# A change to a kernel

A Trainium2 kernel in raw Bass. Each change is traced through the code before it is run; then its result is given, and at the end why.

## The inputs

From the reference program:

~~~python
kernel_name = 'mk_conv_preact_d2_conv_nchw512_d53f94'
~~~

The reference program's inputs, by name, type and shape:

~~~text
x: float32 [2, 512, 64, 64]
L0_conv_ln_w: float32 [512]
L0_conv_ln_b: float32 [512]
L0_conv_in_proj_w: float32 [2048, 512]
L0_conv_conv_w: float32 [1024, 4]
L0_conv_conv_b: float32 [1024]
L0_conv_x_proj_w: float32 [64, 1024]
L0_conv_dt_proj_w: float32 [1024, 32]
L0_conv_dt_proj_b: float32 [1024]
L0_conv_A_log: float32 [1024, 16]
L0_conv_D_skip: float32 [1024]
L0_conv_out_proj_w: float32 [512, 1024]
L1_conv_w_qkv: float32 [1536, 512]
L1_conv_w_out: float32 [512, 512]
L1_conv_b_out: float32 [512]
~~~

## The kernel

This version passes the check below. Parts that the changes do not touch are left out, as marked.

~~~python
import concourse.bass as bass
from concourse import mybir
from concourse.alu_op_type import AluOpType
from contextlib import ExitStack
FP32 = mybir.dt.float32
FP32R = mybir.dt.float32r
ALU = mybir.AluOpType
ACT = mybir.ActivationFunctionType
AX = mybir.AxisListType
P = 128
BATCH, DIM, TOKENS = 2, 512, 4096
CT = DIM // P
T = 512
CB = TOKENS // T
CHUNKS = BATCH * CB
INNER, STATE, TAPS, RANK = 1024, 16, 4, 32
JT = INNER // P
STEPS = JT * STATE
# ... lines 19 to 38 stand in the diff
    engine.wait_ge(sem, value)
def group_coefficients(nc, ctx, block, name, stats, tiles, per_tile, averages, psum, scale, bias):
    mv = ctx.enter_context(nc.sbuf_tensor(f"{name}_mean_var", [P, tiles, 2], FP32))
# ... lines 42 to 84 left out
        act.activation(scale, scale, ACT.Exp, scale=-0.5).then_inc(a_step, 1)
    return vector, tensor, scalar
def mamba_and_linear_attention(nc, x, ln_w, ln_b, in_proj, conv_w, conv_b, x_proj, dt_proj, dt_b, a_log, d_skip,
# ... lines 88 to 92 left out
    bc_d = nc.dram_tensor("b_and_c_rows", [2 * STATE, T], FP32).ap()
    outer = ExitStack()
    with outer:
        def sb(name, shape, stack=outer, dtype=FP32):
            return stack.enter_context(nc.sbuf_tensor(name, shape, dtype))
        def sem(name):
            return outer.enter_context(nc.semaphore(name))
        identity = sb("identity", [P, P])
        averages = sb("averages", [P, P])
        x2_stats = sb("x2_stats", [P, CT, CHUNKS, 6])
        layer0 = ExitStack()
        with layer0:
            w_in = sb("w_in", [P, CT, 2 * INNER], layer0)
            w_out = sb("w_out", [P, JT, DIM], layer0)
            w_x = sb("w_x", [P, JT, P], layer0)
            w_dt = sb("w_dt", [3 * RANK, INNER], layer0, FP32R)
# ... lines 109 to 114 left out
            neg_a = sb("neg_a", [P, JT, STATE], layer0)
            channel_mean = sb("channel_mean", [P, P], layer0)
            eps = sb("eps", [P, 1], layer0)
            keep_now = sb("keep_now", [P, 2], layer0)
            units = sb("units", [P, 2], layer0)
            one, minus_one = units[:, 0:1], units[:, 1:2]
# ... lines 121 to 127 stand in the diff
            raw = sb("raw", [P, T + TAPS - 1], layer0)
            zs = sb("zs", [P, T], layer0)
            halo = sb("halo", [P, JT, TAPS - 1], layer0)
            carry = sb("carry", [P, STEPS], layer0)
# ... lines 132 to 147 stand in the diff
            weights_in = sem("weights_in")
            xin_stage = [sem(f"x_stage{i}") for i in range(2)]
            stats_done = sem("stats_done")
            consts = sem("consts")
            halved = sem("halved")
            dt_high = sem("dt_high")
            a_exp = sem("a_exp")
# ... lines 155 to 161 stand in the diff
                block = setup.enter_context(nc.Block())
                gc_vector, gc_tensor, gc_scalar = group_coefficients(
                    nc, setup, block, "gn0", lambda i: first_stats[:, i, :], BATCH * CT, CB, averages[:, :], pa,
                    gn_scale[:, :], gn_bias[:, :])
                @block.sync
                def _(sp):
                    x_rows = x.rearrange("b (ct p) l -> (b ct) p l", p=P)
                    sp.dma_start(w_in[:, :, :], in_proj.rearrange("(ct p) n -> p ct n", p=P)).then_inc(w_in_loaded, 16)
# ... lines 170 to 231 left out
                def _(act):
                    act.wait_ge(weights_in, 16 * n_weights)
# ... lines 234 to 239 stand in the diff
            mean_mm = sem("mean_mm")
            centered = sem("centered")
# ... lines 242 to 244 left out
            newton = sem("newton")
            scaled = sem("scaled")
            xn_ready = sem("xn_ready")
            in_mm = sem("in_mm")
# ... lines 249 to 253 left out
            xs_ready = sem("xs_ready")
            x_mm = sem("x_mm")
# ... lines 256 to 262 stand in the diff
            sp_step = sem("sp_step")
            sp_rest = sem("sp_rest")
            sp_ln = sem("sp_ln")
            sp_sum = sem("sp_sum")
            delta_ready = sem("delta_ready")
            z_mm = sem("z_mm")
# ... lines 269 to 274 stand in the diff
            hc_ready = sem("hc_ready")
            n_summed = sem("n_summed")
            y_skip = sem("y_skip")
            gated = sem("gated")
            out_mm = sem("out_mm")
            res_loaded = [sem(f"res_loaded{i}") for i in range(2)]
            x2_ready = sem("x2_ready")
            x2_stat = sem("x2_stat")
            x2_stored = [sem(f"x2_stored{i}") for i in range(2)]
            def settle(engine, fence):
                engine.sem_inc(fence, 1)
# ... lines 286 to 294 left out
            with ExitStack() as main:
                block = main.enter_context(nc.Block())
                def sync_chunk(sp, c, scan, front, project):
                    f = c + 1
                    if project:
                        o = c - 1
                        for ct in range(CT + 2):
# ... lines 302 to 306 left out
                            if ct >= 1 and ct - 1 < CT:
                                k = ct - 1
                                sp.wait_ge(x2_stat, CT * o + k + 1)
                                settle(sp, sp_fence)
# ... lines 311 to 329 stand in the diff
                        for n in range(STATE):
                            tile, slot = JT * c + j, STATE * j + n
                            step = STEPS * c + slot
                            if front and slot == 0:
                                wait(act, z_mm, JT * c)
                                settle(act, act_fence)
                                act.dma_start(xn[:, f % 2, :, :], x_v[f // CB, f % CB]).then_inc(x_loaded, 16)
                            if front and slot in NORM:
# ... lines 338 to 342 left out
                                act.activation(xn[:, f % 2, ct, :], xn[:, f % 2, ct, :], ACT.Identity,
                                               scale=gn_scale[:, bass.ds(k, 1)],
                                               bias=gn_bias[:, bass.ds(k, 1)]).then_inc(gn_applied, 1)
                            if front and slot in SQUARE:
                                if slot == SQUARE[0]:
# ... lines 348 to 353 stand in the diff
                                    act.activation(sq[:, ct % 2, :], xn[:, f % 2, ct, :],
                                                   ACT.Square).then_inc(squared, 1)
                            if front and slot == RSTD:
                                act.wait_ge(var_mm, CT * (f + 1))
                                act.activation(sq[:, 0, :], pa[:, :], ACT.Ln, bias=eps[:, 0:1]).then_inc(rstd_guess, 1)
                                act.wait_ge(rstd_guess, 2 * f + 1)
                                act.activation(sq[:, 0, :], sq[:, 0, :], ACT.Exp,
                                               scale=-0.5).then_inc(rstd_guess, 1)
                            if front and AFFINE <= slot < AFFINE + CT:
                                ct = slot - AFFINE
                                if ct == 0:
                                    act.wait_ge(scaled, f + 1)
                                    settle(act, act_fence)
                                act.activation(xn[:, f % 2, ct, :], xn[:, f % 2, ct, :], ACT.Identity,
# ... lines 368 to 374 stand in the diff
                                    act.activation(raw[:, 0:TAPS - 1], halo[:, t, :], ACT.Copy).then_inc(raw_ready, 1)
                                    act.wait_ge(raw_ready, JT * f + t + 1)
                                    act.activation(halo[:, t, :], in_ps[t % 2][:, T - 3:T], ACT.Copy,
                                                   scale=keep_now[:, 1:2]).then_inc(halo_saved, 1)
                                    act.wait_ge(halo_saved, JT * f + t + 1)
# ... lines 380 to 386 stand in the diff
                                    act.activation(xs[:, f % 2, t, :], in_ps[t % 2][:, :], ACT.Tanh).then_inc(tanh_x, 1)
                            if front and slot == DBL:
                                act.wait_ge(x_mm, f + 1)
                                wait(act, dt_mm, JT * f)
                                wait(act, bc_stored, 16 * f)
                                act.activation(bc_rows, pa[3 * RANK:, :], ACT.Copy)
# ... lines 393 to 419 stand in the diff
                                act.activation(zs[:, :], pb[:, :], ACT.Tanh).then_inc(tanh_z, 1)
                            if scan and n > 0 or (j > 0 and scan):
                                prev = step - 1
                                col = STATE * j + n - 1
                                act.wait_ge(h_ready, prev + 1)
                                act.activation(carry[:, col:col + 1], hs[:, (n - 1) % H_RING, T - 1:T], ACT.Copy,
                                               scale=keep_now[:, 0:1]).then_inc(carried, 1)
                            if scan and j == 0 and n == 0 and not (isinstance(c, int) and c == 0):
                                act.wait_ge(h_ready, step)
                                act.activation(carry[:, STEPS - 1:STEPS], hs[:, H_RING - 1, T - 1:T], ACT.Copy,
                                               scale=keep_now[:, 0:1]).then_inc(carried, 1)
                            if (scan or front) and j == 0 and n == 0:
                                wait(act, carried, STEPS * c)
                                wait(act, halo_saved, JT * f)
                                act.activation(keep_now[:, :], keep[:, bass.ds(c + 1, 2)], ACT.Copy).then_inc(keep_set, 1)
                                act.wait_ge(keep_set, c + 2)
                            target = slot + 2
                            if scan if target < STEPS else front:
# ... lines 438 to 446 stand in the diff
                        for n in range(STATE):
                            tile, slot = JT * c + j, STATE * j + n
                            step = STEPS * c + slot
                            if front and slot == CENTER:
                                dve.wait_ge(mean_mm, f + 1)
                                dve.tensor_tensor(xn[:, f % 2, :, :], xn[:, f % 2, :, :],
                                                  pa[:, :].unsqueeze(1).broadcast_to([P, CT, T]),
                                                  ALU.subtract).then_inc(centered, 1)
                            if front and slot == NEWTON:
# ... lines 456 to 461 left out
                                dve.tensor_scalar(sq[:, 1, :], sq[:, 1, :], -0.5, 1.5, ALU.mult,
                                                  ALU.add).then_inc(newton, 1)
                                dve.wait_ge(newton, 4 * f + 3)
                                dve.tensor_tensor(sq[:, 0, :], sq[:, 0, :], sq[:, 1, :], ALU.mult).then_inc(newton, 1)
                            if front and slot == SCALE:
                                dve.wait_ge(newton, 4 * f + 4)
                                dve.tensor_tensor(xn[:, f % 2, :, :], xn[:, f % 2, :, :],
# ... lines 469 to 475 stand in the diff
                                        wait(dve, conv_step, k + s - 1)
                                        w = w_conv[:, t, TAPS - 1 - s:TAPS - s]
# ... lines 478 to 484 stand in the diff
                                                             ALU.mult).then_inc(xs_ready, 1)
                            if front and slot == DT_SPLIT:
                                dve.wait_ge(dbl_ready, f + 1)
                                mid = slice(RANK, 2 * RANK)
                                dve.tensor_tensor(dt_rows[mid, :], pa[mid, :], dt_rows[mid, :],
                                                  ALU.subtract).then_inc(dt_split, 1)
                            if scan and n == Z_SILU:
                                dve.wait_ge(tanh_z, tile + 1)
                                dve.scalar_tensor_tensor(zs[:, :], zs[:, :], 1.0, pb[:, :], ALU.add,
# ... lines 494 to 502 stand in the diff
                                dve.wait_ge(out_mm, CT * o + ct + 1)
                                dve.wait_ge(res_loaded[ct % 2], 16 * (2 * o + ct // 2 + 1))
                                dve.tensor_tensor(xres[:, ct % 2, :], out_ps[ct][:, :], xres[:, ct % 2, :],
                                                  ALU.add).then_inc(x2_ready, 1)
# ... lines 507 to 534 stand in the diff
                    for j in range(JT):
# ... lines 536 to 565 stand in the diff
                    for j in range(JT):
# ... lines 567 to 577 stand in the diff
                                    mm.then_inc(mean_mm, 1)
                            if front and slot in VARIANCE:
                                ct = VARIANCE.index(slot)
                                pe.wait_ge(squared, CT * f + ct + 1)
# ... lines 582 to 601 stand in the diff
                                    pe.wait_ge(xs_ready, JT * (f + 1) - 1)
                                for t in (2 * k, 2 * k + 1):
                                    pe.wait_ge(xs_ready, JT * f + t + 1)
                                    mm = pe.matmul(pa[:, :], w_x[:, t, :], xs[:, f % 2, t, :], start=t == 0,
# ... lines 606 to 655 stand in the diff
                        sp.sem_inc(x2_stored[i], 16)
# ... lines 657 to 1031 left out
~~~

## The check

Each version is built for the chip and then run in the instruction-level simulator with its race detector on. The run must end, and the outputs must be finite and agree with the reference within bounds. A version can fail by a data race, a semaphore race, a deadlock, NaN or inf, wrong values, a read of memory that it has not written, or a refusal by the build. The simulator fills memory that was never written with NaN and refuses most reads of bytes that still belong to an earlier tile.

## Change 1, to the kernel above

~~~diff
--- before.py
+++ after.py
@@ -19,20 +19,26 @@
 GROUP = DIM // 32
 LN_EPS = 1e-5
 GN_EPS = 1e-5
-H_RING, HC_RING, DA_RING = 8, 4, 3
+H_RING, HC_RING, X_RING = 4, 4, 3
 SUM_LAG = 2
+BLOCKS = T // P
+BY_VECTOR = (2, 5, 8, 11, 14, 15)
+BY_TENSOR = (0, 1, 3, 4, 6, 7, 9, 10, 12, 13)
+N_V, N_T = len(BY_VECTOR), len(BY_TENSOR)
 NORM, MEAN, CENTER = (4, 5, 9, 10), (6, 7, 10, 11), 15
 SQUARE, VARIANCE = (17, 20), (17, 18, 20, 21)
 RSTD, NEWTON, SCALE, AFFINE = 24, 26, 27, 29
-OUT_MM = (tuple(range(6, 14)), (17, *range(20, 27)), tuple(range(27, 35)), (33, *range(36, 43)))
-OUT_ADD = (17, 30, 39, 47)
-IN_MM = tuple(42 + 8 * t for t in range(JT))
-TAP3, CONV, TANH, SILU = 6, 8, 10, 12
-X_MM, DBL, DT_SPLIT = (107, 108, 109, 111), 113, 114
-DT_MM, SP_ABS, SP_EXP, SP_ROUND, SP_LN, SP_REST, SP_SUM, SP_DELTA = 14, 1, 3, 4, 6, 7, 9, 10
-DT_MM7, SP_ABS7, SP_EXP7, SP_ROUND7, SP_LN7, SP_REST7, SP_SUM7, SP_DELTA7 = 3, 6, 7, 8, 9, 10, 11, 12
-Z_MM, Z_TANH, Z_SILU = (2, 2, 2, 3), 8, 11
-Y_SKIP, Y_GATE = 3, 5
+OUT_MM = ((0, 0, 1, 2, 3, 3, 9, 9), (12, 12, 13, 13, 14, 16, 16, 18), (25, 25, 26, 27, 28, 28, 29, 29),
+          (30, 32, 32, 33, 34, 35, 35, 36))
+OUT_ADD = (11, 20, 31, 38)
+IN_MM = ((41, 42, 43, 44), (48, 49, 50, 51), (52, 57, 57, 58), (60, 61, 62, 63), (67, 68, 73, 73), (75, 76, 77, 78),
+         (82, 83, 84, 89), (91, 92, 93, 94))
+TAP3, CONV, TANH, SILU = 1, 3, 5, 7
+X_MM, DBL, DT_SPLIT, B_TURN = (98, 99, 100, 102), 104, 105, 107
+DT_MM, SP_ABS, SP_EXP, SP_ROUND, SP_LN, SP_REST, SP_SUM, SP_DELTA = 14, 0, 2, 4, 5, 6, 8, 9
+DU, DU_TURN, DU_T, DU_COPY = 11, 12, 13, 15
+Z_MM, Z_TANH, Z_SILU = (5, 6, 7, 8), 9, 10
+Y_COPY, Y_BACK, Y_SKIP, Y_GATE = 2, 3, 4, 5
 def wait(engine, sem, value):
     if isinstance(value, int) and value <= 0:
         return
@@ -121,7 +127,9 @@
             keep = sb("keep", [P, CHUNKS + 2], layer0)
             gn_scale = sb("gn_scale", [P, BATCH * CT], layer0)
             gn_bias = sb("gn_bias", [P, BATCH * CT], layer0)
-            bc = sb("bc", [P, 2, STATE, T], layer0)
+            c_rows = sb("c_rows", [P, STATE, T], layer0)
+            b_rows = sb("b_rows", [P, N_V, T], layer0)
+            b_diag = sb("b_diag", [P, N_T, BLOCKS, P], layer0)
             xs = sb("xs", [P, 2, JT, T], layer0)
             xn = sb("xn", [P, 2, CT, T], layer0)
             sq = sb("sq", [P, 2, T], layer0)
@@ -132,16 +140,18 @@
             sp_e = sb("sp_e", [P, T], layer0)
             sp_w = sb("sp_w", [P, T], layer0)
             sp_l = sb("sp_l", [P, T], layer0)
-            sp_m = sb("sp_m", [P, T], layer0)
             delta = sb("delta", [P, 2, T], layer0)
+            du = sb("du", [P, T], layer0)
+            du_t = sb("du_t", [P, T], layer0)
+            da = sb("da", [P, X_RING, T], layer0)
             hs = sb("hs", [P, H_RING, T], layer0)
             hc = sb("hc", [P, HC_RING, T], layer0)
             xres = sb("xres", [P, 2, T], layer0)
             dt_rows = sb("dt_rows", [3 * RANK, T], layer0, FP32R)
             banks = [layer0.enter_context(nc.psum_tensor(f"bank{i}", [P, T], FP32)) for i in range(8)]
-            y_ps, da_ps = banks[0], banks[1:4]
+            y_ps, x_ps = banks[0], banks[1:4]
             du_ps, pa, pb, pout = banks[4:8]
-            out_ps = (pout, pout, pa, pout)
+            out_ps = (pout, pout, pout, pa)
             in_ps = (pa, pout)
             bc_rows = sq[3 * RANK:, 0, :]
             w_in_loaded, w_out_loaded = sem("w_in_loaded"), sem("w_out_loaded")
@@ -155,7 +165,7 @@
             gn_done = sem("gn_done")
             n_weights = 9
             with ExitStack() as setup:
-                stage = bc[:, :, :, :].rearrange("p a n t -> p a (n t)")
+                stage = c_rows[:, :, :].rearrange("p (a n) t -> p a (n t)", a=2)
                 w_dt_raw = xs[0:3 * RANK, 0, 0:INNER // T, :].rearrange("p a t -> p (a t)")
                 first_stats = sq[:, :, :].rearrange("p a t -> p (a t)")[:, 0:BATCH * CT * CB * 6]
                 first_stats = first_stats.rearrange("p (i s) -> p i s", i=BATCH * CT)
@@ -234,6 +244,7 @@
                     act.activation(neg_a[:, :, :], neg_a[:, :, :], ACT.Exp).then_inc(a_exp, 1)
                     gc_scalar(act)
             sp_fence, act_fence = sem("sp_fence"), sem("act_fence")
+            pool_fence, pe_fence = sem("pool_fence"), sem("pe_fence")
             keep_set, carried = sem("keep_set"), sem("carried")
             x_loaded = sem("x_loaded")
             gn_applied = sem("gn_applied")
@@ -256,7 +267,8 @@
             dt_split = sem("dt_split")
             dbl_ready = sem("dbl_ready")
             bc_stored = sem("bc_stored")
-            bc_loaded = [sem(f"bc_loaded{n}") for n in range(STATE)]
+            c_loaded = [sem(f"c_loaded{n}") for n in range(STATE)]
+            b_loaded = [sem(f"b_loaded{v}") for v in range(N_V)]
             dt_mm = sem("dt_mm")
             dt_read = sem("dt_read")
             sp_exp = sem("sp_exp")
@@ -269,6 +281,10 @@
             tanh_z = sem("tanh_z")
             zs_ready = sem("zs_ready")
             du_ready = sem("du_ready")
+            du_turned, du_t_ready, du_copied = sem("du_turned"), sem("du_t_ready"), sem("du_copied")
+            b_turned, diag_ready = sem("b_turned"), sem("diag_ready")
+            dbu_mm = sem("dbu_mm")
+            y_copied, y_back = sem("y_copied"), sem("y_back")
             da_ready = sem("da_ready")
             dbu_ready = sem("dbu_ready")
             h_ready = sem("h_ready")
@@ -311,19 +327,22 @@
                                 sp.dma_start(x2_v[o // CB, o % CB, k],
                                              xres[:, k % 2, :]).then_inc(x2_stored[k % 2], 16)
                     if front:
-                        wait(sp, dbu_ready, STEPS * c + STATE + 1)
+                        wait(sp, hc_ready, STEPS * c + STATE)
                         settle(sp, sp_fence)
                         sp.wait_ge(dbl_ready, f + 1)
                         sp.dma_start(bc_d, bc_rows).then_inc(bc_stored, 16)
                         sp.wait_ge(bc_stored, 16 * (f + 1))
                         settle(sp, sp_fence)
                         for n in range(STATE):
-                            wait(sp, dbu_ready, STEPS * c + (JT - 1) * STATE + n + 1)
+                            if n in BY_VECTOR:
+                                v = BY_VECTOR.index(n)
+                                wait(sp, dbu_ready, N_V * (JT * (c + 1) - 1) + v + 1)
+                                sp.dma_start(b_rows[:, v, :],
+                                             bc_d[n:n + 1, :].partition_broadcast(P)).then_inc(b_loaded[v], 16)
                             wait(sp, hc_ready, STEPS * c + (JT - 1) * STATE + n + 1)
-                            for k in range(2):
-                                row = STATE * k + n
-                                sp.dma_start(bc[:, k, n, :],
-                                             bc_d[row:row + 1, :].partition_broadcast(P)).then_inc(bc_loaded[n], 16)
+                            sp.dma_start(c_rows[:, n, :],
+                                         bc_d[STATE + n:STATE + n + 1, :].partition_broadcast(P)
+                                         ).then_inc(c_loaded[n], 16)
                 def scalar_chunk(act, c, scan, front, project):
                     f = c + 1
                     for j in range(JT):
@@ -348,6 +367,7 @@
                                     act.wait_ge(centered, f + 1)
                                 for ct in ((0, 1) if slot == SQUARE[0] else (2, 3)):
                                     wait(act, bc_stored, 16 * f)
+                                    wait(act, b_turned, f)
                                     wait(act, var_mm, CT * f + ct - 1)
                                     wait(act, scaled, f)
                                     settle(act, act_fence)
@@ -368,7 +388,7 @@
                                                scale=w_ln[:, ct:ct + 1],
                                                bias=b_ln[:, ct:ct + 1]).then_inc(xn_ready, 1)
                             for t in range(JT) if front else ():
-                                if slot == IN_MM[t] + TAP3:
+                                if slot == IN_MM[t][-1] + TAP3:
                                     act.wait_ge(in_mm, JT * f + t + 1)
                                     wait(act, conv_step, (TAPS - 1) * (JT * f + t))
                                     act.activation(raw[:, TAPS - 1:], in_ps[t % 2][:, :], ACT.Copy)
@@ -380,7 +400,7 @@
                                     act.activation(in_ps[t % 2][:, :], in_ps[t % 2][:, :], ACT.Identity,
                                                    scale=w_conv[:, t, TAPS - 1:TAPS],
                                                    bias=b_conv[:, t:t + 1]).then_inc(tap3, 1)
-                                if slot == IN_MM[t] + TANH:
+                                if slot == IN_MM[t][-1] + TANH:
                                     act.wait_ge(conv_step, (TAPS - 1) * (JT * f + t + 1))
                                     wait(act, out_mm, CT * c)
                                     settle(act, act_fence)
@@ -393,27 +413,42 @@
                                 act.activation(dt_rows[:, :], pa[0:3 * RANK, :], ACT.Copy).then_inc(dbl_ready, 1)
                             if front if j == 7 else scan:
                                 nt = tile + 1
-                                dt_ps = pout if j == 7 else pb
                                 jn = (j + 1) % JT
-                                if n == (SP_ABS7 if j == 7 else SP_ABS):
+                                if n == SP_ABS:
                                     act.wait_ge(dt_mm, nt + 1)
                                     wait(act, delta_ready, nt)
-                                    act.activation(sp_e[:, :], dt_ps[:, :], ACT.Abs,
+                                    act.activation(sp_e[:, :], pb[:, :], ACT.Abs,
                                                    bias=b_dt[:, jn:jn + 1]).then_inc(sp_exp, 1)
-                                    act.activation(sp_m[:, :], dt_ps[:, :], ACT.Relu,
+                                    wait(act, da_ready, STATE * tile)
+                                    wait(act, du_ready, tile)
+                                    act.activation(delta[:, jn % 2, :], pb[:, :], ACT.Relu,
                                                    bias=b_dt[:, jn:jn + 1]).then_inc(dt_read, 1)
-                                if n == (SP_EXP7 if j == 7 else SP_EXP):
+                                if n == SP_EXP:
                                     act.wait_ge(sp_exp, 2 * nt + 1)
                                     act.activation(sp_e[:, :], sp_e[:, :], ACT.Exp, scale=-1.0).then_inc(sp_exp, 1)
+                                if n == SP_EXP + 1:
                                     act.wait_ge(sp_exp, 2 * nt + 2)
                                     act.activation(sp_w[:, :], sp_e[:, :], ACT.Identity,
-                                                   bias=one[:, 0:1]).then_inc(sp_step, 1)
-                                if n == (SP_ROUND7 if j == 7 else SP_ROUND):
+                                                   bias=one).then_inc(sp_step, 1)
+                                if n == SP_ROUND:
                                     act.wait_ge(sp_step, 2 * nt + 1)
                                     act.activation(sp_w[:, :], sp_w[:, :], ACT.Identity,
-                                                   bias=minus_one[:, 0:1]).then_inc(sp_step, 1)
-                                if n == (SP_LN7 if j == 7 else SP_LN):
-                                    act.activation(sp_l[:, :], sp_e[:, :], ACT.Ln, bias=one[:, 0:1]).then_inc(sp_ln, 1)
+                                                   bias=minus_one).then_inc(sp_step, 1)
+                                if n == SP_LN:
+                                    wait(act, y_back, tile)
+                                    act.activation(sp_l[:, :], sp_e[:, :], ACT.Ln, bias=one).then_inc(sp_ln, 1)
+                                if n == DU_T:
+                                    act.wait_ge(du_turned, nt + 1)
+                                    wait(act, dbu_mm, N_T * nt)
+                                    act.activation(du_t[:, :], pb[:, :], ACT.Copy).then_inc(du_t_ready, 1)
+                                if n == DU_COPY:
+                                    act.wait_ge(du_ready, nt + 1)
+                                    wait(act, dbu_ready, N_V * nt)
+                                    act.activation(du_ps[:, :], du[:, :], ACT.Copy).then_inc(du_copied, 1)
+                            if n == Y_COPY and ((scan and j > 0) or (project and j == 0)):
+                                act.wait_ge(n_summed, STATE * tile)
+                                act.wait_ge(sp_sum, tile)
+                                act.activation(sp_l[:, :], y_ps[:, :], ACT.Copy).then_inc(y_copied, 1)
                             if scan and n == Z_TANH:
                                 act.wait_ge(z_mm, tile + 1)
                                 wait(act, gated, tile)
@@ -438,9 +473,10 @@
                                 jn, nn = target // STATE % JT, target % STATE
                                 if nn == 0:
                                     act.wait_ge(delta_ready, tile + 2)
-                                wait(act, h_ready, step + (target % STEPS < DA_RING - 1))
-                                act.activation(da_ps[target % STEPS % DA_RING][:, :], delta[:, jn % 2, :], ACT.Exp,
-                                               scale=neg_a[:, jn, nn:nn + 1]).then_inc(da_ready, 1)
+                                wait(act, h_ready, step + (target % STEPS < X_RING - 1))
+                                x = target % STEPS % X_RING
+                                act.activation(x_ps[x][:, :] if nn in BY_VECTOR else da[:, x, :], delta[:, jn % 2, :],
+                                               ACT.Exp, scale=neg_a[:, jn, nn:nn + 1]).then_inc(da_ready, 1)
                 def vector_chunk(dve, c, scan, front, project):
                     f = c + 1
                     for j in range(JT):
@@ -469,7 +505,7 @@
                                                   sq[:, 0:1, :].broadcast_to([P, CT, T]),
                                                   ALU.mult).then_inc(scaled, 1)
                             for t in range(JT) if front else ():
-                                if slot == IN_MM[t] + CONV:
+                                if slot == IN_MM[t][-1] + CONV:
                                     dve.wait_ge(tap3, JT * f + t + 1)
                                     k = (TAPS - 1) * (JT * f + t)
                                     for s in range(1, TAPS):
@@ -478,7 +514,7 @@
                                         dve.scalar_tensor_tensor(in_ps[t % 2][:, :], raw[:, TAPS - 1 - s:TAPS - 1 - s + T], w,
                                                                  in_ps[t % 2][:, :], ALU.mult,
                                                                  ALU.add).then_inc(conv_step, 1)
-                                if slot == IN_MM[t] + SILU:
+                                if slot == IN_MM[t][-1] + SILU:
                                     dve.wait_ge(tanh_x, JT * f + t + 1)
                                     half = xs[:, f % 2, t, :]
                                     dve.scalar_tensor_tensor(half, half, 1.0, in_ps[t % 2][:, :], ALU.add,
@@ -494,9 +530,9 @@
                                                          ALU.mult).then_inc(zs_ready, 1)
                             if n == Y_SKIP and ((scan and j > 0) or (project and j == 0)):
                                 jp, o = (j - 1) % JT, (c if j > 0 else c - 1)
-                                dve.wait_ge(n_summed, STATE * tile)
+                                dve.wait_ge(y_back, tile)
                                 dve.scalar_tensor_tensor(xs[:, o % 2, jp, :], xs[:, o % 2, jp, :], skip[:, jp:jp + 1],
-                                                         y_ps[:, :], ALU.mult, ALU.add).then_inc(y_skip, 1)
+                                                         pb[:, :], ALU.mult, ALU.add).then_inc(y_skip, 1)
                             if project and slot in OUT_ADD:
                                 ct = OUT_ADD.index(slot)
                                 o = c - 1
@@ -507,28 +543,38 @@
                                 dve.wait_ge(x2_ready, CT * o + ct + 1)
                                 dve.bn_stats(x2_stats[:, ct, bass.ds(o, 1), :].rearrange("p a s -> p (a s)"),
                                              xres[:, ct % 2, :]).then_inc(x2_stat, 1)
-                            last = j == JT - 1 and n == STATE - 1
-                            if (scan and not last) or (last and front):
-                                nn, jn = (n + 1) % STATE, (j + (n + 1) // STATE) % JT
-                                cn = c + 1 if last else c
-                                if nn == 0:
-                                    wait(dve, dbu_ready, step + 1)
-                                    dve.wait_ge(delta_ready, tile + 2)
-                                    wait(dve, xs_ready, JT * cn + jn + 1)
-                                    dve.tensor_tensor(du_ps[:, :], delta[:, jn % 2, :], xs[:, cn % 2, jn, :],
-                                                      ALU.mult).then_inc(du_ready, 1)
-                                    dve.wait_ge(du_ready, tile + 2)
-                                if jn == 0:
-                                    dve.wait_ge(bc_loaded[nn], 32 * (cn + 1))
+                            if front and j == JT - 1 and n in BY_TENSOR:
+                                w = BY_TENSOR.index(n)
+                                dve.wait_ge(b_turned, f + 1)
+                                wait(dve, dbu_mm, N_T * (tile if scan else 0) + (w + 1 if scan else 0))
+                                row = pa[:, 0:BLOCKS * 2 * STATE].rearrange("p (q r) -> p q r", q=BLOCKS)
+                                dve.tensor_tensor(b_diag[:, w, :, :],
+                                                  identity[:, :].unsqueeze(1).broadcast_to([P, BLOCKS, P]),
+                                                  row[:, :, n:n + 1].broadcast_to([P, BLOCKS, P]),
+                                                  ALU.mult).then_inc(diag_ready, 1)
+                            if scan and n + 1 in BY_VECTOR:
+                                nn = n + 1
+                                v = BY_VECTOR.index(nn)
+                                if v == 0:
+                                    dve.wait_ge(du_copied, tile + 1)
+                                if j == 0:
+                                    dve.wait_ge(b_loaded[v], 16 * (c + 1))
                                 wait(dve, hc_ready, step + 2 - H_RING)
                                 wait(dve, carried, step + 2 - H_RING)
-                                dve.tensor_tensor(hs[:, nn % H_RING, :], du_ps[:, :], bc[:, 0, nn, :],
+                                dve.tensor_tensor(hs[:, nn % H_RING, :], du_ps[:, :], b_rows[:, v, :],
                                                   ALU.mult).then_inc(dbu_ready, 1)
                             if scan:
                                 dve.wait_ge(da_ready, step + 1)
-                                dve.wait_ge(dbu_ready, step + 1)
-                                dve.tensor_tensor_scan(hs[:, n % H_RING, :], da_ps[slot % DA_RING][:, :],
-                                                       hs[:, n % H_RING, :],
+                                x = slot % X_RING
+                                if n in BY_VECTOR:
+                                    dve.wait_ge(dbu_ready, N_V * tile + BY_VECTOR.index(n) + 1)
+                                    decay, inflow = x_ps[x][:, :], hs[:, n % H_RING, :]
+                                else:
+                                    dve.wait_ge(dbu_mm, N_T * tile + BY_TENSOR.index(n) + 1)
+                                    wait(dve, hc_ready, step + 1 - H_RING)
+                                    wait(dve, carried, step + 1 - H_RING)
+                                    decay, inflow = da[:, x, :], x_ps[x][:, :]
+                                dve.tensor_tensor_scan(hs[:, n % H_RING, :], decay, inflow,
                                                        carry[:, STATE * j + n:STATE * j + n + 1], ALU.mult,
                                                        ALU.add).then_inc(h_ready, 1)
                 def gpsimd_chunk(pool, c, scan, front, project):
@@ -536,30 +582,42 @@
                         for n in range(STATE):
                             tile, slot = JT * c + j, STATE * j + n
                             step = STEPS * c + slot
-                            if (front if j == 7 else scan) and n == (SP_REST7 if j == 7 else SP_REST):
-                                pool.wait_ge(sp_step, 2 * tile + 4)
+                            nt = tile + 1
+                            if (front if j == 7 else scan) and n == SP_REST:
+                                pool.wait_ge(sp_step, 2 * nt + 2)
                                 pool.tensor_tensor(sp_w[:, :], sp_w[:, :], sp_e[:, :], ALU.subtract).then_inc(sp_rest, 1)
-                            nt = tile + 1
-                            if (front if j == 7 else scan) and n == (SP_SUM7 if j == 7 else SP_SUM):
+                            if (front if j == 7 else scan) and n == SP_SUM:
                                 pool.wait_ge(sp_ln, nt + 1)
-                                pool.tensor_tensor(sp_m[:, :], sp_m[:, :], sp_l[:, :], ALU.add).then_inc(sp_sum, 1)
-                            if (front if j == 7 else scan) and n == (SP_DELTA7 if j == 7 else SP_DELTA):
+                                pool.wait_ge(dt_read, nt + 1)
+                                pool.tensor_tensor(delta[:, (j + 1) % 2, :], delta[:, (j + 1) % 2, :], sp_l[:, :],
+                                                   ALU.add).then_inc(sp_sum, 1)
+                            if (front if j == 7 else scan) and n == SP_DELTA:
                                 pool.wait_ge(sp_sum, nt + 1)
                                 pool.wait_ge(sp_rest, nt + 1)
-                                wait(pool, da_ready, STATE * (nt - 1))
-                                wait(pool, du_ready, nt - 1)
-                                pool.tensor_tensor(delta[:, (j + 1) % 2, :], sp_m[:, :], sp_w[:, :],
+                                pool.tensor_tensor(delta[:, (j + 1) % 2, :], delta[:, (j + 1) % 2, :], sp_w[:, :],
                                                    ALU.subtract).then_inc(delta_ready, 1)
+                            if (front if j == 7 else scan) and n == DU:
+                                cn, jn = (c + 1 if j == 7 else c), (j + 1) % JT
+                                pool.wait_ge(delta_ready, nt + 1)
+                                wait(pool, xs_ready, JT * cn + jn + 1)
+                                wait(pool, du_turned, nt)
+                                wait(pool, du_copied, nt)
+                                settle(pool, pool_fence)
+                                pool.tensor_tensor(du[:, :], delta[:, jn % 2, :], xs[:, cn % 2, jn, :],
+                                                   ALU.mult).then_inc(du_ready, 1)
                             if n == Y_GATE and ((scan and j > 0) or (project and j == 0)):
                                 jp, o = (j - 1) % JT, (c if j > 0 else c - 1)
                                 pool.wait_ge(y_skip, tile)
                                 pool.wait_ge(zs_ready, tile)
+                                settle(pool, pool_fence)
                                 pool.tensor_tensor(xs[:, o % 2, jp, :], xs[:, o % 2, jp, :], zs[:, :],
                                                    ALU.mult).then_inc(gated, 1)
                             if scan:
+                                if j == 0:
+                                    pool.wait_ge(c_loaded[n], 16 * (c + 1))
                                 pool.wait_ge(h_ready, step + 1)
                                 wait(pool, n_summed, step + 1 - HC_RING)
-                                pool.tensor_tensor(hc[:, n % HC_RING, :], hs[:, n % H_RING, :], bc[:, 1, n, :],
+                                pool.tensor_tensor(hc[:, n % HC_RING, :], hs[:, n % H_RING, :], c_rows[:, n, :],
                                                    ALU.mult).then_inc(hc_ready, 1)
                 def tensor_chunk(pe, c, scan, front, project):
                     f = c + 1
@@ -567,11 +625,48 @@
                         for n in range(STATE):
                             tile, slot = JT * c + j, STATE * j + n
                             step = STEPS * c + slot
+                            target = slot + 2
+                            nn, jn = target % STATE, target // STATE % JT
+                            if (scan if target < STEPS else front) and nn in BY_TENSOR:
+                                w = BY_TENSOR.index(nn)
+                                cn = c if target < STEPS else c + 1
+                                if w == 0:
+                                    pe.wait_ge(du_t_ready, JT * cn + jn + 1)
+                                if jn == 0:
+                                    pe.wait_ge(diag_ready, N_T * cn + w + 1)
+                                wait(pe, h_ready, step + (target % STEPS < X_RING - 1))
+                                for q in range(BLOCKS):
+                                    mm = pe.matmul(x_ps[target % STEPS % X_RING][:, q * P:(q + 1) * P],
+                                                   du_t[:, q * P:(q + 1) * P], b_diag[:, w, q, :], start=True, stop=True)
+                                mm.then_inc(dbu_mm, 1)
+                            if n == Y_BACK and ((scan and j > 0) or (project and j == 0)):
+                                pe.wait_ge(y_copied, tile)
+                                if front if j == 7 else scan:
+                                    pe.wait_ge(dt_read, tile + 2)
+                                for q in range(BLOCKS):
+                                    mm = pe.transpose(pb[:, q * P:(q + 1) * P], sp_l[:, q * P:(q + 1) * P],
+                                                      identity[:, :])
+                                mm.then_inc(y_back, 1)
+                            if n == DU_TURN and (front if j == 7 else scan):
+                                pe.wait_ge(du_ready, tile + 2)
+                                wait(pe, zs_ready, tile + 1 if scan else 0)
+                                for q in range(BLOCKS):
+                                    mm = pe.transpose(pb[:, q * P:(q + 1) * P], du[:, q * P:(q + 1) * P],
+                                                      identity[:, :])
+                                mm.then_inc(du_turned, 1)
+                            if front and slot == B_TURN:
+                                pe.wait_ge(dt_split, f + 1)
+                                settle(pe, pe_fence)
+                                for q in range(BLOCKS):
+                                    mm = pe.transpose(pa[:, q * 2 * STATE:(q + 1) * 2 * STATE],
+                                                      bc_rows[:, q * P:(q + 1) * P],
+                                                      identity[3 * RANK:, 3 * RANK:])
+                                mm.then_inc(b_turned, 1)
                             if front and slot in MEAN:
                                 ct = MEAN.index(slot)
                                 pe.wait_ge(gn_applied, CT * f + ct + 1)
                                 if ct == 0:
-                                    wait(pe, dt_split, f)
+                                    wait(pe, diag_ready, N_T * f)
                                 mm = pe.matmul(pa[:, :], channel_mean[:, :], xn[:, f % 2, ct, :], start=ct == 0,
                                                stop=ct == CT - 1)
                                 if ct == CT - 1:
@@ -582,20 +677,20 @@
                                 pe.matmul(pa[:, :], channel_mean[:, :], sq[:, ct % 2, :], start=ct == 0,
                                           stop=ct == CT - 1).then_inc(var_mm, 1)
                             for t in range(JT) if front else ():
-                                ct = slot - IN_MM[t]
-                                if not 0 <= ct < CT:
-                                    continue
-                                if ct == 0 and t < 2:
-                                    pe.wait_ge(xn_ready, CT * (f + 1))
-                                    wait(pe, x2_ready, CT * (c - 1) + 3 + t)
-                                    if not project:
-                                        pe.wait_ge(newton, 4 * f + 2)
-                                elif ct == 0:
-                                    pe.wait_ge(xs_ready, JT * f + t - 1)
-                                mm = pe.matmul(in_ps[t % 2][:, :], w_in[:, ct, t * P:(t + 1) * P], xn[:, f % 2, ct, :],
-                                               start=ct == 0, stop=ct == CT - 1)
-                                if ct == CT - 1:
-                                    mm.then_inc(in_mm, 1)
+                                for ct in range(CT):
+                                    if slot != IN_MM[t][ct]:
+                                        continue
+                                    if ct == 0 and t < 2:
+                                        pe.wait_ge(xn_ready, CT * (f + 1))
+                                        wait(pe, x2_ready, CT * (c - 1) + 4 - t)
+                                        if not project:
+                                            pe.wait_ge(newton, 4 * f + 2)
+                                    elif ct == 0:
+                                        pe.wait_ge(xs_ready, JT * f + t - 1)
+                                    mm = pe.matmul(in_ps[t % 2][:, :], w_in[:, ct, t * P:(t + 1) * P], xn[:, f % 2, ct, :],
+                                                   start=ct == 0, stop=ct == CT - 1)
+                                    if ct == CT - 1:
+                                        mm.then_inc(in_mm, 1)
                             if front and slot in X_MM:
                                 k = X_MM.index(slot)
                                 if k == 0:
@@ -606,50 +701,53 @@
                                                    stop=t == JT - 1)
                                 if k == 3:
                                     mm.then_inc(x_mm, 1)
-                            if n == DT_MM and (scan and j < 6 or front and j == 7):
-                                wait(pe, zs_ready, tile + 1 if scan else 0)
+                            if n == DT_MM and (scan if j < 6 else front):
+                                wait(pe, du_t_ready, tile + 2 if scan or j == 7 else 0)
                                 jd = (j + 2) % JT
+                                if j >= 6:
+                                    pe.wait_ge(dt_split, f + 1)
                                 pe.matmul(pb[:, :], w_dt[:, jd * P:(jd + 1) * P], dt_rows[:, :], start=True,
-                                          stop=True).then_inc(dt_mm, 1)
-                            if front and j == 7 and n == DT_MM7:
-                                pe.wait_ge(dt_split, f + 1)
-                                pe.wait_ge(xs_ready, JT * (f + 1))
-                                pe.matmul(pout[:, :], w_dt[:, 0:P], dt_rows[:, :], start=True,
                                           stop=True).then_inc(dt_mm, 1)
                             for ct in range(CT) if scan else ():
                                 if n != Z_MM[ct]:
                                     continue
                                 if ct == 0:
-                                    pe.wait_ge(dt_read, tile + 1 + (j < 7))
-                                    wait(pe, zs_ready, tile)
+                                    if front if j == 7 else True:
+                                        pe.wait_ge(dt_read, tile + 2)
+                                    wait(pe, y_skip, tile)
                                 lo = INNER + j * P
                                 mm = pe.matmul(pb[:, :], w_in[:, ct, lo:lo + P], xn[:, c % 2, ct, :], start=ct == 0,
                                                stop=ct == CT - 1)
                                 if ct == CT - 1:
                                     mm.then_inc(z_mm, 1)
                             for ct in range(CT) if project else ():
-                                if slot not in OUT_MM[ct]:
-                                    continue
-                                k, o = OUT_MM[ct].index(slot), c - 1
-                                if ct == 0:
-                                    pe.wait_ge(gated, JT * (c - 1) + k + 1)
-                                if k == 0 and ct == 0 and scan:
-                                    pe.wait_ge(dt_read, JT * c + 1)
-                                elif k == 0 and ct in (1, 3):
-                                    pe.wait_ge(x2_ready, CT * o + ct - ct // 3)
-                                elif k == 0 and ct == 2 and front:
-                                    pe.wait_ge(newton, 4 * f + 2)
-                                mm = pe.matmul(out_ps[ct][:, :], w_out[:, k, ct * P:(ct + 1) * P], xs[:, o % 2, k, :],
-                                               start=k == 0, stop=k == JT - 1)
-                                if k == JT - 1:
-                                    mm.then_inc(out_mm, 1)
+                                for k in range(JT):
+                                    if slot != OUT_MM[ct][k]:
+                                        continue
+                                    o = c - 1
+                                    if ct == 0:
+                                        pe.wait_ge(gated, JT * (c - 1) + k + 1)
+                                    if k == 0 and ct > 0:
+                                        pe.wait_ge(x2_ready, CT * o + min(ct, 2))
+                                    if k == 0 and ct == 3 and front:
+                                        pe.wait_ge(newton, 4 * f + 2)
+                                    if k == 0 and ct == 0:
+                                        wait(pe, xs_ready, JT * c if scan else 0)
+                                    mm = pe.matmul(out_ps[ct][:, :], w_out[:, k, ct * P:(ct + 1) * P], xs[:, o % 2, k, :],
+                                                   start=k == 0, stop=k == JT - 1)
+                                    if k == JT - 1:
+                                        mm.then_inc(out_mm, 1)
                             if (scan and slot >= SUM_LAG) or (project and slot < SUM_LAG):
                                 js, ns = (slot - SUM_LAG) // STATE % JT, (slot - SUM_LAG) % STATE
                                 pe.wait_ge(hc_ready, step - SUM_LAG + 1)
                                 if ns == 0:
-                                    wait(pe, y_skip, tile)
-                                pe.matmul(y_ps[:, :], identity[:, :], hc[:, ns % HC_RING, :], start=ns == 0,
-                                          stop=ns == STATE - 1).then_inc(n_summed, 1)
+                                    wait(pe, y_copied, tile)
+                                for q in range(BLOCKS):
+                                    mm = pe.matmul(y_ps[:, q * P:(q + 1) * P],
+                                                   hc[:, ns % HC_RING, q * P:(q + 1) * P], identity[:, :],
+                                                   start=ns == 0 and q == 0, stop=ns == STATE - 1,
+                                                   is_transpose=True, skip_group_check=True)
+                                mm.then_inc(n_summed, 1)
                 @block.sync
                 def _(sp):
                     for i in range(2):
~~~

### Trace

1. Hunks in order.
 - Constants: `H_RING` 8→4, `DA_RING`→`X_RING`=3, new `BY_VECTOR`/`BY_TENSOR` (6 and 10 states), new slot tables.
 - Buffers: `bc` becomes `c_rows`, `b_rows`, `b_diag`; `sp_m` goes; `du`, `du_t`, `da` come; banks 1–3 become `x_ps`; `out_ps` = (pout, pout, pout, pa).
 - `stage` becomes a view of `c_rows`; new fences and semaphores.
 - Sync: B and C rows loaded separately. Scalar: softplus in `delta`, `DU_T`, `DU_COPY`, `Y_COPY`. Vector: `b_diag`, two inflow paths, `Y_SKIP` from `pb`. GpSimd: `du`. Tensor: diagonal matmuls, transposes, transposed sum in `y_ps`, new waits.

2. SBUF per partition. Removed: `bc` 65536, `sp_m` 2048, four `hs` rows 8192, together 75776. Added: `c_rows` 32768, `b_rows` 12288, `b_diag` 10·4·128·4 = 20480, `du` and `du_t` 4096, `da` 6144, together 75776. The net is zero. `stage` is now [P, 2, 4096], still one TOKENS row per half; its uses are left out.

3. Mathematics of the new path. `du_t` block q is [token, channel]; with `b_diag` = identity·B[token], the matmul gives du[channel, token]·B[token]. `bc_rows` has 32 rows starting at partition 96, so the transpose yields [128, 32] at columns 32q, and `row[:, :, n:n+1]` picks B row n. C is loaded from `STATE + n`. Each vector instruction has one PSUM tensor input (`x_ps`, `pb` or `pa`), and no GpSimd operand is in PSUM.

4. `x_ps` ring. Target 5 at slot 3 uses bank 2, last used by step 2; the wait is `h_ready` ≥ 3. Targets 128 and 129 (slots 126, 127) map to 0 and 1, last used by steps 126 and 127 themselves; the `target % STEPS < X_RING - 1` term adds one. Both PE and Scalar carry this wait, so one bank is never held by two engines.

5. `hs` ring of 4. A tensor-fed scan at step s overwrites s-4 and waits `hc_ready` and `carried` ≥ s-3. The vector multiply at iteration s fills s+1 and waits s-2. Both match, and 16 is a multiple of 4.

6. `pb` over one tile t: `DT_MM` at n=14 of t-1; Abs/Relu read at n=0 (`dt_read` reaches t+2); `Y_BACK` at n=3 waits `dt_read` t+2; `Y_SKIP` at 4; `Z_MM` at 5–8 waits `y_skip` t; tanh and silu at 9–10; `DU_TURN` at 12 waits `zs_ready` t+1; Scalar copies at 13; `DT_MM` at 14 waits `du_t_ready` t+2. Every handover has its wait. At c=16, `Y_BACK` waits only `y_copied` 128; that follows from the sum of tile 127, whose `h_ready` comes after `Z_SILU` in the vector FIFO.

7. Does `Y_COPY` overwrite `sp_l` too early? It waits `sp_sum` ≥ tile, but the sum for tile t was made in tile t-1 and brings the count to t+1. At t=3 the wait asks for 3, with 4 needed. Scalar has earlier passed `act.wait_ge(delta_ready, tile + 2)` at n=14 of t-1, which is `delta_ready` ≥ t+1, and GpSimd raises that only after `pool.wait_ge(sp_sum, nt + 1)`. That line orders the read; at c=16, 128 is the final count.

8. `delta`. Relu at tile t writes the half used by tile t-1: it waits `da_ready` 16t and `du_ready` t. GpSimd's add waits `dt_read`; exps wait `delta_ready`. `du` is rewritten only after `du_turned` and `du_copied` nt; `du_t` only after `dbu_mm` 10·nt; `du_ps` after `dbu_ready` 6·nt. First trip c=-1, j=7: nt=0, all earlier counts are zero and skipped.

9. `dt_mm`. At c=-1, j=6 and j=7 give 2 (tiles 0, 1). At c=0, j=0..5 bring 8, which equals `JT * f` at `DBL` for f=1. `DT_MM` at j≥6 waits `dt_split`. With no front at c=15 neither runs, and no reader expects them.

10. `pa`. `B_TURN` (slot 107) waits `dt_split`, which follows `dbl_ready`, so both Scalar copies and the vector read are done. Diagonals are made at slots 112–125; `MEAN` waits `diag_ready` 10f. `b_diag[w]` is overwritten after `dbu_mm` 10·tile+w+1. `OUT_MM[3]` at slot 30 waits `newton`; without front (c=15) PE has already waited all of `diag_ready` by slot 11. `IN_MM` t=0 waits x2 count 4 for `pa`, t=1 waits 3 for `pout`: the right adds.

11. `pout` at `OUT_MM[0][0]`, slot 0: `wait(pe, xs_ready, JT * c ...)` asks for 8c, while the last SILU in `pout` makes 8(c+1). The X_MM loop in iteration c-1 has waited `JT * f + t + 1` up to 8(c+1) on the same queue, so the weaker wait leaves no gap.

12. Rows from DRAM. `bc_d` is rewritten after `hc_ready` STEPS·c+16; each of those steps waited `c_loaded[n]`, and through `h_ready` the six `b_loaded` waits. `b_rows[v]` waits `dbu_ready` 6(8(c+1)-1)+v+1, the last reader. Square overwrites `sq` only after `b_turned` f.

13. Deadlock search. PE n=3 needs Scalar n=2, which needs PE sums of n=1. PE n=12 needs `du_ready` from GpSimd n=11; before that GpSimd needs `hc` of step 10, which needs `n_summed` through step 6, while PE has summed through 9. PE n=14 needs Scalar n=13, which needs PE n=12. `OUT_ADD` 11, 20, 31, 38 follow the last matmuls 9, 18, 29, 36 and precede the next dependants 12, 25, 41. SILU at 51, 58, 65, 70, 80, 85 precedes `IN_MM` of t+2 at 52, 60, 67, 75, 82, 91. No cycle appears.

14. `y_ps`: only ns=0, q=0 has `start`. The Trainium skill's PSUM page says that this clears the bits of the whole bank in the written quadrants, so q=1..3 overwrite first and later sums add. The PSUM page excludes accumulation for 1- and 2-byte transposes; these are fp32, and it says an fp32 transpose sets the bits. Whether the simulator adds in transpose mode for fp32 is not stated outright, so a residual doubt remains. PE's first write of tile t at n=2 waits `y_copied` t.

15. Weighing. The apparent short counts in steps 7 and 11 are covered by other waits. The riskiest new access is the accumulating fp32 transpose into `y_ps`; `start=ns == 0 and q == 0` handles the bits correctly, and the failure it could bring is wrong values. The forecast is a pass.

Verdict before the run: it passes the check (chance of passing: 70 in 100).

### Result

The version passed the check. It also gave the right result on a Trainium2 chip.

## Why change 1 passed

A near version deadlocked:

~~~text
DeadlockException: Deadlock detected!
simulate(): machine quiescent with 6 timeline(s) still parked — deadlock:
  Core 0: PE waits for DVE, DVE waits for PE.
  The program has branches, so an instruction said to be still to come may never run.
  Core 0: PE is stuck at I-10165 (EventSemaphore, just before kernel.py:696): xs_ready (Sem135) is 15 and must be >= 16. DVE I-4470 (TensorScalarPtr, kernel.py:519) would add 1, but comes 8 instructions after I-4457, where DVE is stuck; 8 more instructions would add to it.
[cut]
~~~

From that version to this one (the hunks that bear on the fault; 4 others are left out):

~~~diff
--- before.py
+++ after.py
@@ -35,5 +35,5 @@
          (82, 83, 84, 89), (91, 92, 93, 94))
 TAP3, CONV, TANH, SILU = 1, 3, 5, 7
-X_MM, DBL, DT_SPLIT, B_TURN = (96, 98, 99, 102), 104, 105, 107
+X_MM, DBL, DT_SPLIT, B_TURN = (98, 99, 100, 102), 104, 105, 107
 DT_MM, SP_ABS, SP_EXP, SP_ROUND, SP_LN, SP_REST, SP_SUM, SP_DELTA = 14, 0, 2, 4, 5, 6, 8, 9
 DU, DU_TURN, DU_T, DU_COPY = 11, 12, 13, 15
@@ -153,5 +153,5 @@
             du_ps, pa, pb, pout = banks[4:8]
             out_ps = (pout, pout, pout, pa)
-            in_ps = (pout, pa)
+            in_ps = (pa, pout)
             bc_rows = sq[3 * RANK:, 0, :]
             w_in_loaded, w_out_loaded = sem("w_in_loaded"), sem("w_out_loaded")
@@ -679,5 +683,5 @@
                                     if ct == 0 and t < 2:
                                         pe.wait_ge(xn_ready, CT * (f + 1))
-                                        wait(pe, x2_ready, CT * (c - 1) + 3 + t)
+                                        wait(pe, x2_ready, CT * (c - 1) + 4 - t)
                                         if not project:
                                             pe.wait_ge(newton, 4 * f + 2)
@@ -691,5 +695,5 @@
                                 k = X_MM.index(slot)
                                 if k == 0:
-                                    pe.wait_ge(xs_ready, JT * (f + 1))
+                                    pe.wait_ge(xs_ready, JT * (f + 1) - 1)
                                 for t in (2 * k, 2 * k + 1):
                                     pe.wait_ge(xs_ready, JT * f + t + 1)
~~~

The place most likely to break is PE's queue around `X_MM`, where PE waits for DVE while DVE's scans wait for PE's diagonal matmuls.

The near version put `X_MM[0]` at slot 96 and waited there for `JT * (f + 1)`, which is 16 at f=1. The message shows `xs_ready` at 15. The missing increment is the SILU of t=7, at slot 94 + 7 = 101. DVE must first pass the scan of slot 99 (n=3, in `BY_TENSOR`), whose `dbu_mm` PE issues at slot 97, behind the stuck wait. That pair is likely; the message does not print DVE's semaphore.

The wait of 16 was needed there because `in_ps = (pout, pa)` put t=7 in `pa`, the bank that `X_MM` overwrites. Here `in_ps = (pa, pout)` puts t=6 last in `pa`, so `pe.wait_ge(xs_ready, JT * (f + 1) - 1)` suffices. That SILU is at slot 89 + 7 = 96, before `X_MM[0]` at 98. The full count is needed only at k=3, slot 102, when PE has issued inflows through target 103, past slot 101. `CT * (c - 1) + 4 - t` follows the swap: t=0 awaits the add from `pa`.

The rule comes from the code: a wait on an in-order queue must not need work that depends on that queue's later instructions.

The trace in hindsight. The forecast was right, but the deciding place was not tested. Step 13 lists SILU slots for t=0 to 5 against `IN_MM` and ends "No cycle appears"; t=6 at 96 and t=7 at 101 were never set against `X_MM` at 98, 99, 100, 102. Step 10 likewise leaves out the handover of `pa` from t=6 to `X_MM`.

Step 3's list "(`x_ps`, `pb` or `pa`)" is incomplete: the vector inflow reads `du_ps`, and the convolution also reads `pout`.

The other counts hold on recount, the 75776 bytes and the covered waits of steps 7 and 11 included. Step 14's doubt about accumulating fp32 transposes is settled by the pass and the right chip result.

To carry over. When slot tables or PSUM bank assignments move, set each PE wait's slot against the slot of the DVE instruction that meets it, and check that the DVE instructions before it need no PE work from behind the wait.
